# A change to a kernel

A Trainium2 kernel in raw Bass for eight cores. Each change is traced through the code before it is run; then its result is given, and at the end why.

## The inputs

From the reference program:

~~~python
kernel_name = 'mk_seq_postln_d1_jaxref_r4_db0c2b'
~~~

The reference program's inputs, by name, type and shape, before any split over the cores:

~~~text
L0_attn_hidden_states: float32 [2, 2048, 512]
L0_attn_Wq: float32 [512, 512]
L0_attn_bq: float32 [512]
L0_attn_Wk: float32 [256, 512]
L0_attn_bk: float32 [256]
L0_attn_Wv: float32 [256, 512]
L0_attn_bv: float32 [256]
L0_attn_Wo: float32 [512, 512]
L0_attn_bo: float32 [512]
L0_attn_rand_matrix: float32 [16, 32]
L0_ffn_gate_W_packed: int32 [4096, 256]
L0_ffn_gate_scales: float32 [4096, 16]
L0_ffn_up_W_packed: int32 [4096, 256]
L0_ffn_up_scales: float32 [4096, 16]
L0_ffn_down_W_packed: int32 [512, 2048]
L0_ffn_down_scales: float32 [512, 128]
~~~

## The kernel

This version passes the check below. Parts that the changes do not touch are left out, as marked.

~~~python
from contextlib import ExitStack
import concourse.bass as bass
from concourse import mybir
ALU = mybir.AluOpType
ACT = mybir.ActivationFunctionType
AX = mybir.AxisListType
F32 = mybir.dt.float32
F16 = mybir.dt.float16
I32 = mybir.dt.int32
U16 = mybir.dt.uint16
U8 = mybir.dt.uint8
F8 = mybir.dt.float8e5
P = 128
CORES = 8
HID = 512
HEADS = 16
KV_HEADS = 8
GROUP = HEADS // KV_HEADS
D = HID // HEADS
E = D // 2
BATCH = 2
SEQ = 2048
TOKENS = BATCH * SEQ
MLP = 4096
TB = TOKENS // CORES
QUARTERS = SEQ // TB
TT = TB // P
KT = HID // P
KVW = KV_HEADS * D
QKV = HID + 2 * KVW
HALF_HEADS = HEADS // 2
HALF_ROWS = TB // 2
QK_JOBS = (KVW + HID) // P
JOBS_OF = (range(0, 4), range(4, 6))
NORM_HEADS = KV_HEADS + HEADS
FIRST_HEADS = KV_HEADS + HALF_HEADS
UNITS = 2 * TT
CH = 512
CHUNKS = MLP // CH
NT = CH // P
UC = 512
UNIT_KINDS = (("hidden", 0), ("hidden", 1), ("hidden", 2), ("down", 0), ("hidden", 3), ("down", 1))
UPC = len(UNIT_KINDS)
ALL_UNITS = CHUNKS * UPC
UW = 2 * UC
WBUF = UPC * 2 * UW
HALVES = ((0, 0), (0, 1), (1, 0))
W_SCALE = 256.0
X1_SCALE = 1024.0
FFN_SCALE = 256.0
INTER_SCALE = 0.25
G_SCALE = X1_SCALE * FFN_SCALE
FP4_BITS = 2.0 ** 14
LN_EPS = 1e-5
NORM_EPS = 1e-6
TWO_PI = 6.283185307179586
HALF_TURN = 3.1415925
ROUND = 1.5 * 2.0 ** 23
GELU_C = 0.7978845608028654
GELU_A = 0.044715
RSQRT_SEED = float(0x5F3759DF - (2 << 23) - (1 << 31))
WARM_UPS = 10
PAIRS = HALF_HEADS * KV_HEADS
SCORE_SCALE = -2.0 * GROUP / D
SCORE_SHIFT = GROUP * E / D / SCORE_SCALE
O_SCALE = 8.0
ATT_SCALE = SCORE_SCALE / (O_SCALE * W_SCALE)
C_IDENT = 0
C_ONES4 = C_IDENT + P
ONES_AT = FIRST_HEADS - 4
C_SIGN = C_ONES4 + 2 * FIRST_HEADS - 4
C_BIAS = C_SIGN + 1
C_END = C_BIAS + QK_JOBS
S_SUM, S_MEAN, S_SQUARES, S_VAR, S_ROOT, S_STEP, S_DEV, S_VAR64, S_SHIFT, S_EPS, S_END = range(0, 44, 4)
BOTH = ((0, HALF_ROWS), (HALF_ROWS, TB))
HALF_TURNS_FROM = 0
TURNS = ([(0, nt, lo, hi) for lo, hi in BOTH for nt in range(NT)] +
         [(c, nt, 0, TB) for c in range(1, CHUNKS - 1) for nt in range(NT)] +
         [(CHUNKS - 1, nt, 0, TB) for nt in range(HALF_TURNS_FROM)] +
         [(CHUNKS - 1, nt, lo, hi) for lo, hi in BOTH for nt in range(HALF_TURNS_FROM, NT)])
LAST = len(TURNS)
def downs_before(turn):
    return sum((hi - lo) // P for _, _, lo, hi in TURNS[:max(turn, 0)])
def last_turn(chunk, row=None):
    return max(t for t, (c, _, lo, hi) in enumerate(TURNS) if c == chunk and (row is None or lo <= row < hi))
def turn_that_held(turn):
    _, nt, lo, hi = TURNS[turn]
    return max((t for t in range(turn) if TURNS[t][1] == nt and TURNS[t][2] < hi and lo < TURNS[t][3]), default=-1)
def unit_of(chunk, kind, n):
    return chunk * UPC + UNIT_KINDS.index((kind, n))
def units_of_turn(turn):
    return UNIT_PLAN.get(turn, ())
class Own:
    def __init__(self, eng, sem):
        self.eng, self.sem, self.n = eng, sem, 0
    def tick(self, ins):
        ins.then_inc(self.sem, 1)
        self.n += 1
    def wait(self, but=0):
        self.eng.wait_ge(self.sem, self.n - but)
    def done(self, ins):
        self.tick(ins)
        self.wait()
def build(nc, xblk, x_rows, wqkv_d, wo_d, r_d, consts_d, bv_d, bo_d, table_d, codes_d, scales_d, out):
    with ExitStack() as ctx:
        def sb(name, cols, dt=F32):
            return ctx.enter_context(nc.sbuf_tensor(name, [P, cols], dt))
        def sem(name):
            return ctx.enter_context(nc.semaphore(name))
        def carve(t, off, cols, dt=F32):
            size = 2 if t.dtype == F16 else 4
            nbytes = cols * (2 if dt in (F16, U16) else 4)
            v = t[:, off // size:(off + nbytes) // size]
            return v if t.dtype == dt else v.bitcast(dt)
        WCOLS = QKV // 2
        PART = KT * WCOLS
        ZA = sb("zone_a", HALF_HEADS * KV_HEADS * TT * D)
        ZB = sb("zone_b", QK_JOBS * 3 * TB)
        ZC = sb("zone_c", 2 * 2 * PART, F16)
        ZD = sb("zone_d", 4 * HALF_HEADS * KV_HEADS * E)
        W0 = sb("weights_0", WBUF, F16)
        XT = sb("x_transposed", 2 * KT * TB, F16)
        WO = sb("wo_rows", KT * HID)
        XROWS = sb("rows", TT * HID)
        TAB = sb("rotary_table", 2 * TB)
        ANG = sb("angles", 512 + TT * KV_HEADS * E + HALF_HEADS * E)
        V = sb("values", TT * KVW)
        OT = sb("o_transposed", 2 * KT * P)
        CODES = sb("code_ring", 2 * UC, I32)
        SCL = sb("scale_ring", 2 * UC)
        C8 = sb("codes8", 2 * UC, U8)
        BITS = sb("fp4_bits", 2 * UW, U8)
        SIGN = sb("fp4_sign", UW, U8)
# ... lines 134 to 137 left out
        MISC = sb("misc", sum(n for _, n in misc_cols))
# ... lines 139 to 161 left out
        dif = ZD[:, :].rearrange("p (u n) -> p u n", u=4)
        inter = carve(ZD, 0, NT * 2 * TB, F16).rearrange("p (s h n) -> p s h n", s=NT, h=2)
        xt = XT[:, :].rearrange("p (h k n) -> p h k n", h=2, k=KT)
        wo = WO[:, :].rearrange("p (k n) -> p k n", k=KT)
# ... lines 166 to 174 left out
        def heads_of(half):
            return 4 * len(JOBS_OF[half])
        def unit_weights(u, half):
            base = ((u % UPC) * 2 + half) * UW
            return weights[(u // UPC) % 3][:, base:base + UW]
        def hidden_weight(c, m, kt, half, nt):
            base = (kt % 2) * UC + (kt // 2 * 2 + m) * P
            return unit_weights(unit_of(c, "hidden", nt), half)[:, base:base + P]
        def down_weight(c, nt, half):
            return unit_weights(unit_of(c, "down", nt // 2), half)[:, (nt % 2) * UC:(nt % 2 + 1) * UC]
        def two(t, n, cols):
            return t[:, (n % 2) * cols:(n % 2 + 1) * cols]
        def by_nibble(v):
            return v.rearrange("p (n c) -> p n c", n=2)
        bank = [ctx.enter_context(nc.psum_tensor(f"bank{b}", [P, 512], F32))[:, :] for b in range(8)]
# ... lines 190 to 221 left out
        c8_ready, w32_ready = sem("c8_ready"), sem("w32_ready")
# ... lines 223 to 233 left out
        def ge(eng, semaphore, value):
            if value > 0:
                eng.wait_ge(semaphore, value)
        def stat_of(base, of_rows):
            return stat[:, base + of_rows.start:base + of_rows.stop]
        def raw_score(u):
            if u in POOL_UNITS:
                return score[:, u, :]
            at = DVE_UNITS.index(u)
            return score_bank[:, at * PAIRS:(at + 1) * PAIRS]
        def product_operands(n):
            rt, tt = divmod(n, TT)
            half, quarter = divmod(rt, 2)
            shape = [P, HALF_HEADS // 2, KV_HEADS, D]
            heads = slice(quarter * (HALF_HEADS // 2), (quarter + 1) * (HALF_HEADS // 2))
            return (prod[half][:, heads, :, tt, :],
                    raw_score(half * TT + tt).rearrange("p (h g) -> p h g", g=KV_HEADS)[:, heads, :].unsqueeze(3)
                    .to_broadcast(shape),
                    val[:, tt, :].rearrange("p (g d) -> p g d", d=D).unsqueeze(1).to_broadcast(shape))
        def difference_operands(u, queries):
            shape = [P, HALF_HEADS, KV_HEADS, E]
            return (dif[:, u % 4, :].rearrange("p (h g e) -> p h g e", h=HALF_HEADS, g=KV_HEADS),
                    queries.rearrange("p (h e) -> p h e", e=E).unsqueeze(2).to_broadcast(shape),
                    key_angles[:, u % TT, :].rearrange("p (g e) -> p g e", e=E).unsqueeze(1).to_broadcast(shape))
        def differences_by_vector(below):
            return below - sum(1 for u in POOL_DIFFERENCES if u < below)
        def products_by(pool, below):
            order = [n for step, n in (POOL_ORDER if pool else VECTOR_ORDER) if step == "product"]
            return max(i + 1 for i, n in enumerate(order) if n < below)
        @block.sync
        def _(sp):
            def load_weights(c, k):
                sp.dma_start(wraw[:, c, k, :], wqkv_d[c, k]).then_inc(wraw_loaded[c][k], 16)
# ... lines 267 to 272 left out
            def load_unit(u):
                ge(sp, c8_ready, u - 1)
                sp.dma_start(two(CODES, u, UC), codes_d[u]).then_inc(codes_loaded[u % 2], 16)
                ge(sp, w32_ready, u - 1)
                sp.dma_start(two(SCL, u, UC), scales_d[u]).then_inc(scales_loaded[u % 2], 16)
# ... lines 278 to 286 left out
            for rt in range(TT):
                if rt == TT - 1:
                    sp.wait_ge(out_ready, 1)
                else:
                    sp.wait_ge(out_shifted, rt + 1)
                sp.dma_start(out[rt * P:(rt + 1) * P, :], rows[:, rt, :]).then_inc(out_written, 16)
            sp.wait_ge(out_written, 16 * TT)
        @block.gpsimd
        def _(pool):
            def x_low(k):
                pool.wait_ge(x_hi, k + 1)
                nc.gpsimd.tensor_tensor(xt[:, 1, k, :], xs[:, k, :], xt[:, 0, k, :], ALU.subtract).then_inc(x_lo, 1)
            def rows_bias(rt):
                if rt == 0:
                    pool.wait_ge(biases_loaded, 16 * 2)
                    pool.wait_ge(rows_loaded, 16)
                nc.gpsimd.tensor_tensor(rows[:, rt, :], rows[:, rt, :], bo, ALU.add).then_inc(rows_biased, 1)
            for k in range(KT):
                x_low(k)
            def product(n):
                rt, tt = divmod(n, TT)
                pool.wait_ge(score_ready, POOL_UNITS.index(rt // 2 * TT + tt) + 1)
                pool.wait_ge(value_used, tt // 2 + 1)
                to, scores, values = product_operands(n)
                nc.gpsimd.tensor_tensor(to, scores, values, ALU.mult).then_inc(prod_ready_pool, 1)
            def difference(u):
                pool.wait_ge(pool_angles_ready, 1)
                to, of_queries, of_keys = difference_operands(u, pool_queries)
                nc.gpsimd.tensor_tensor(to, of_queries, of_keys, ALU.subtract).then_inc(dif_ready_pool, 1)
            def wo_low(_):
                pool.wait_ge(wo_hi, 1)
                nc.gpsimd.tensor_tensor(wo_halves[:, 1], wo, wo_halves[:, 0], ALU.subtract).then_inc(wo_lo, 1)
            def turned_low(rt):
                pool.wait_ge(ot_kept, rt - TT // 2 + 1)
                nc.gpsimd.tensor_tensor(ot[:, rt % 2, 1, :], ot32[:, rt % 2, :], ot[:, rt % 2, 0, :],
                                        ALU.subtract).then_inc(ot_lo_pool, 1)
            steps = {"wo_low": wo_low, "turned_low": turned_low, "rows_bias": rows_bias, "product": product, "dif": difference}
            for step, n in POOL_ORDER:
                steps[step](n)
        @block.scalar
        def _(act):
            def weights_high(c, k):
                act.wait_ge(wraw_loaded[c][k], 16)
                nc.scalar.activation(wqkv[:, c, 0, k, :], wraw[:, c, k, :], ACT.Copy, scale=W_SCALE).then_inc(wqkv_hi, 1)
            def square(k):
                act.wait_ge(job_ready, k + 1)
                nc.scalar.activation(squares[:, k, :], job[k], ACT.Square, bias=biases[:, k:k + 1]).then_inc(squared, 1)
            def root(half):
                act.wait_ge(norm_summed, half + 1)
                count = heads_of(half)
                nc.scalar.activation(roots[0:count, :], norm_bank[0:count, :], ACT.Sqrt).then_inc(norm_ready, 1)
            def sine(u):
                if u in POOL_DIFFERENCES:
                    act.wait_ge(dif_ready_pool, 1)
                else:
                    act.wait_ge(dif_ready, differences_by_vector(u + 1))
                nc.scalar.activation(dif[:, u % 4, :], dif[:, u % 4, :], ACT.Sin, scale=HALF_TURN).then_inc(sin_ready, 1)
                act.wait_ge(sin_ready, u + 1)
                nc.scalar.activation(dif[:, u % 4, :], dif[:, u % 4, :], ACT.Square).then_inc(sin2_ready, 1)
            def rescore(u):
                act.wait_ge(dif_used, u + 1)
                nc.scalar.activation(score[:, u, :], score[:, u, :], ACT.Copy,
                                     bias=SCORE_SHIFT).then_inc(score_ready, 1)
            def wo_split(k):
                if k == 0:
                    act.wait_ge(wo_loaded, 16)
                    act.wait_ge(value_ready, 2)
                    act.wait_ge(job_ready, QK_JOBS)
                nc.scalar.activation(wo[:, k, :], wo[:, k, :], ACT.Copy, scale=W_SCALE).then_inc(wo_scaled, 1)
                act.wait_ge(wo_scaled, k + 1)
                last = nc.scalar.activation(wo_halves[:, 0, k, :], wo[:, k, :], ACT.Copy)
                if k == KT - 1:
                    last.then_inc(wo_hi, 1)
            def turned(rt):
                act.wait_ge(sum_ready, rt + 1)
                ge(act, att_ready, rt - 1)
                nc.scalar.activation(ot[:, rt % 2, 0, :], row_bank[rt], ACT.Copy, scale=O_SCALE).then_inc(ot_hi, 1)
                if rt >= TT // 2:
                    nc.scalar.activation(ot32[:, rt % 2, :], row_bank[rt], ACT.Copy, scale=O_SCALE).then_inc(ot_kept, 1)
            def keep_high(rt):
                act.wait_ge(tr_ready, rt + 1)
                nc.scalar.activation(xt[:, 0, :, rt * P:(rt + 1) * P], row_bank[rt].rearrange("p (k n) -> p k n", k=KT),
                                     ACT.Copy, scale=X1_SCALE).then_inc(x1_hi, 1)
            def narrow(u):
                act.wait_ge(codes_loaded[u % 2], 16 * (u // 2 + 1))
                ge(act, w32_ready, u - 1)
                nc.scalar.activation(two(C8, u, UC),
                                     two(CODES, u, UC).bitcast(U8).rearrange("p (n four) -> p n four", four=4)[:, :, 0],
                                     ACT.Copy).then_inc(c8_ready, 1)
            def weight_high(u):
                act.wait_ge(w32_ready, u + 1)
                chunk = u // UPC
                if u % UPC == 0:
                    if chunk == 1:
                        act.wait_ge(sum_ready, TT // 2)
                    elif chunk == 2:
                        act.wait_ge(sum_ready, TT)
                    elif chunk >= 3:
                        act.wait_ge(down_ready, downs_before(last_turn(chunk - 3) + 1))
                nc.scalar.activation(unit_weights(u, 0), two(W32, u, UW), ACT.Copy).then_inc(weight_hi, 1)
            def gate_square(t):
                _, _, lo, hi = TURNS[t]
                act.wait_ge(gate_ready, t + 1)
                ge(act, inter_ready, t - 1)
                nc.scalar.activation(zbuf[:, t % 2, lo:hi], gate[t % 2][:, lo:hi], ACT.Square,
                                     scale=GELU_A ** 0.5 / G_SCALE).then_inc(gate_squared, 1)
            def tanh(t):
                _, _, lo, hi = TURNS[t]
                act.wait_ge(z_ready, t + 1)
                nc.scalar.activation(zbuf[:, t % 2, lo:hi], zbuf[:, t % 2, lo:hi], ACT.Tanh,
                                     scale=GELU_C / G_SCALE).then_inc(tanh_ready, 1)
            def spread(n):
                norm, rt = divmod(n, TT)
                act.wait_ge(mean_ready, n + 1)
                nc.scalar.activation(row_bank[rt], rows[:, rt, :], ACT.Square, bias=stat[:, S_MEAN + rt:S_MEAN + rt + 1],
                                     accum_out=stat[:, S_SQUARES + rt:S_SQUARES + rt + 1]).then_inc(spread_ready, 1)
            def deviation(of_rows, norm):
                act.wait_ge(spread_ready, norm * TT + of_rows.stop)
                nc.scalar.activation(stat_of(S_DEV, of_rows), stat_of(S_SQUARES, of_rows), ACT.Sqrt,
                                     bias=stat[:, S_EPS:S_EPS + 1], scale=4.0 / HID).then_inc(deviation_ready, 1)
            def standardise_x1(rt):
                act.wait_ge(x1_shift_ready, 1)
                nc.scalar.activation(rows[:, rt, :], rows[:, rt, :], ACT.Identity, bias=stat[:, S_SHIFT + rt:S_SHIFT + rt + 1],
                                     scale=stat[:, S_ROOT + rt:S_ROOT + rt + 1]).then_inc(x1_ready, 1)
            def standardise(rt):
                act.wait_ge(shift_ready, rt // 2 + 1)
                nc.scalar.activation(rows[:, rt, :], rows[:, rt, :], ACT.Identity, bias=stat[:, S_SHIFT + rt:S_SHIFT + rt + 1],
                                     scale=stat[:, S_ROOT + rt:S_ROOT + rt + 1]).then_inc(out_shifted, 1)
            def inter_high(t):
                _, nt, lo, hi = TURNS[t]
                act.wait_ge(inter_ready, t + 1)
                ge(act, down_ready, downs_before(turn_that_held(t) + 1))
                nc.scalar.activation(inter[:, nt, 0, lo:hi], inter32[:, t % 2, lo:hi], ACT.Copy).then_inc(inter_hi, 1)
            for k in range(KT):
                act.wait_ge(x_loaded[k], 16)
                nc.scalar.activation(xt[:, 0, k, :], xs[:, k, :], ACT.Copy).then_inc(x_hi, 1)
                weights_high(0, k)
            steps = {"square": square, "root": root, "sine": sine, "rescore": rescore, "wo_split": wo_split, "turned": turned,
                     "keep_high": keep_high, "narrow": narrow, "whi": weight_high, "spread": spread, "deviation": lambda half: deviation(range(2 * half, 2 * half + 2), 0), "x1": standardise_x1,
                     "weights_high": lambda k: weights_high(1, k), "prepared": lambda _: act.wait_ge(prepared, 2)}
            for step, n in SCALAR_ORDER:
                steps[step](n)
            for t in range(LAST):
# ... lines 430 to 432 left out
                for u in units:
                    narrow(u)
                gate_square(t)
                for u in units_of_turn(t - 1)[-1:]:
# ... lines 437 to 445 left out
            for rt in (2, 3):
                spread(TT + rt)
                deviation(range(rt, rt + 1), 1)
            standardise(2)
        @block.vector
        def _(dve):
            own = Own(dve, own_sem)
            own_dq = Own(dve, own_dq_sem)
            def weights_low(c, k):
                dve.wait_ge(wqkv_hi, c * KT + k + 1)
                nc.vector.scalar_tensor_tensor(wqkv[:, c, 1, k, :], wraw[:, c, k, :], W_SCALE, wqkv[:, c, 0, k, :],
                                               ALU.mult, ALU.subtract).then_inc(wqkv_lo, 1)
            def prepare(_):
                dve.wait_ge(constants_loaded, 16 * 2)
                nc.vector.tensor_scalar(biases, cst[:, C_BIAS:C_END], W_SCALE, None, ALU.mult).then_inc(prepared, 1)
                nc.vector.tensor_scalar(rdir[:, 4 * E:], rdir[:, 4 * E:], cst[:, C_SIGN:C_SIGN + 1], None,
                                        ALU.mult).then_inc(prepared, 1)
                dve.wait_ge(prepared, 2)
            def rotate(k):
                if k == 0:
                    dve.wait_ge(table_loaded, 16)
                dve.wait_ge(squared, k + 1)
                for c in range(2):
                    last = nc.vector.scalar_tensor_tensor(ring32[k][:, c * TB:(c + 1) * TB], job[k], biases[:, k:k + 1],
                                                          tab[:, c, :], ALU.add, ALU.mult)
                last.then_inc(rotated, 1)
            def value(pair):
                if pair == 0:
                    dve.wait_ge(biases_loaded, 16 * 2)
                dve.wait_ge(value_ready, pair + 1)
                nc.vector.scalar_tensor_tensor(
                    val[:, 2 * pair:2 * pair + 2, :], value_bank[pair].rearrange("p (t n) -> p t n", t=2), 1.0 / W_SCALE,
                    bv.unsqueeze(1).to_broadcast([P, 2, KVW]), ALU.mult, ALU.add).then_inc(value_used, 1)
            def norm_inverse(half):
                dve.wait_ge(norm_turned, half + 1)
                r = norms[half]
                own.done(nc.vector.tensor_scalar(
                    r, norm_bank[:, 0:TT * heads_of(half)].rearrange("p (t n) -> p t n", t=TT),
                    NORM_EPS * W_SCALE, TWO_PI, ALU.max, ALU.mult))
                nc.vector.reciprocal(r, r).then_inc(norm_used, 1)
            def normalise(n):
                half, tiles = (0, slice(2 * n, 2 * n + 2)) if n < 2 else (1, slice(0, TT))
                bank_ = feat[half][n % 2]
                count = tiles.stop - tiles.start
                dve.wait_ge(norm_used, half + 1)
                dve.wait_ge(feat_ready, n + 1)
                mine = ANG[:, 0:512] if half == 0 else bank_
                own.done(nc.vector.tensor_tensor(
                    mine.rearrange("p (t h e) -> p t h e", t=count, e=E),
                    bank_.rearrange("p (t h e) -> p t h e", t=count, e=E),
                    norms[half][:, tiles, :].unsqueeze(3).to_broadcast([P, count, heads_of(half), E]), ALU.mult))
                own.done(nc.vector.tensor_scalar(turns, mine, ROUND, None, ALU.add))
                if half == 0:
                    by_tile = [v.rearrange("p (t n) -> p t n", t=count) for v in (turns, mine, bank_)]
# ... lines 500 to 507 left out
                    if in_bank < count:
                        nc.vector.scalar_tensor_tensor(
                            pool_queries, by_tile[0][:, in_bank, queries], ROUND,
                            by_tile[1][:, in_bank, queries], ALU.subtract, ALU.subtract).then_inc(pool_angles_ready, 1)
                else:
                    own.tick(nc.vector.scalar_tensor_tensor(mine, turns, ROUND, mine, ALU.subtract, ALU.subtract))
                own.wait()
            def difference(u):
                half, tt = divmod(u, TT)
                ge(dve, dif_used, u - 3)
                if half == 0:
                    queries = feat[0][tt // 2].rearrange("p (t n) -> p t n", t=2)[:, tt % 2, KV_HEADS * E:]
                else:
                    queries = feat[1][0].rearrange("p (t n) -> p t n", t=TT)[:, tt, :]
                to, of_queries, of_keys = difference_operands(u, queries)
                nc.vector.tensor_tensor(to, of_queries, of_keys, ALU.subtract).then_inc(dif_ready, 1)
            def scores(u):
                dve.wait_ge(sin2_ready, u + 1)
                if u == DVE_UNITS[0]:
                    dve.wait_ge(value_used, 2)
                nc.vector.tensor_reduce(raw_score(u), dif[:, u % 4, :].rearrange("p (n e) -> p n e", e=E),
                                        AX.X, ALU.add).then_inc(dif_used, 1)
            def product(n):
                rt, tt = divmod(n, TT)
                dve.wait_ge(dif_used, rt // 2 * TT + tt + 1)
                dve.wait_ge(value_used, tt // 2 + 1)
                to, scores, values = product_operands(n)
                nc.vector.scalar_tensor_tensor(to, scores, SCORE_SHIFT, values, ALU.add, ALU.mult).then_inc(prod_ready, 1)
            def mean(of_rows):
                nc.vector.tensor_scalar(stat_of(S_MEAN, of_rows), stat_of(S_SUM, of_rows), -1.0 / HID, None,
                                        ALU.mult).then_inc(mean_ready, len(of_rows))
            def add_to_rows(rt, psum, scale):
                own.tick(nc.vector.scalar_tensor_tensor(rows[:, rt, :], psum, scale, rows[:, rt, :], ALU.mult, ALU.add,
                                                        accum_out=stat[:, S_SUM + rt:S_SUM + rt + 1]))
            def add_attention(rt):
                dve.wait_ge(rows_biased, rt + 1)
                dve.wait_ge(att_ready, rt + 1)
                add_to_rows(rt, row_bank[rt], ATT_SCALE)
                own.wait()
                mean(range(rt, rt + 1))
            def newton_seed(of_rows, norm):
                squares_, y, t, v4 = [stat_of(base, of_rows) for base in (S_SQUARES, S_ROOT, S_STEP, S_VAR)]
                dve.wait_ge(spread_ready, norm * TT + of_rows.stop)
                own.done(nc.vector.tensor_scalar(v4, squares_, 4.0 / HID, 4.0 * LN_EPS, ALU.mult, ALU.add))
                own.tick(nc.vector.tensor_scalar(t.bitcast(I32), v4.bitcast(I32), 1, None, ALU.logical_shift_right))
                own.tick(nc.vector.tensor_scalar(stat_of(S_DEV, of_rows), squares_, 16.0 / HID, 16.0 * LN_EPS, ALU.mult, ALU.add))
                own.wait(but=1)
                own.tick(nc.vector.tensor_scalar(y.bitcast(I32), t.bitcast(I32), -1.0, RSQRT_SEED, ALU.mult, ALU.add))
                own.tick(nc.vector.tensor_scalar(stat_of(S_VAR64, of_rows), squares_, 64.0 / HID, 64.0 * LN_EPS, ALU.mult, ALU.add))
            def newton_step(of_rows, v):
                own.wait()
                for rt in of_rows:
                    y, t = stat[:, S_ROOT + rt:S_ROOT + rt + 1], stat[:, S_STEP + rt:S_STEP + rt + 1]
                    own.tick(nc.vector.tensor_scalar(t, y, y, stat[:, v + rt:v + rt + 1], ALU.mult, ALU.mult))
                for rt in of_rows:
                    y, t = stat[:, S_ROOT + rt:S_ROOT + rt + 1], stat[:, S_STEP + rt:S_STEP + rt + 1]
                    own.wait(but=len(of_rows) - 1)
                    own.tick(nc.vector.scalar_tensor_tensor(y, t, -3.0, y, ALU.add, ALU.mult))
            def inverse_root(of_rows, norm):
                newton_seed(of_rows, norm)
                for v in (S_VAR64, S_DEV, S_VAR):
                    newton_step(of_rows, v)
            def variance(of_rows, norm):
                dve.wait_ge(spread_ready, norm * TT + of_rows.stop)
                own.tick(nc.vector.tensor_scalar(stat_of(S_VAR, of_rows), stat_of(S_SQUARES, of_rows), -4.0 / HID, -4.0 * LN_EPS,
                                                 ALU.mult, ALU.add))
            def refined_root(of_rows, deviations):
                y, t, v4, dev = [stat_of(base, of_rows) for base in (S_ROOT, S_STEP, S_VAR, S_DEV)]
                dve.wait_ge(deviation_ready, deviations)
                own.done(nc.vector.reciprocal(y, dev))
                if len(of_rows) == 1:
                    own.done(nc.vector.tensor_scalar(t, y, y, v4, ALU.mult, ALU.mult))
                else:
                    own.done(nc.vector.tensor_tensor(t, y, y, ALU.mult))
                    own.done(nc.vector.tensor_tensor(t, t, v4, ALU.mult))
                own.done(nc.vector.scalar_tensor_tensor(y, t, 3.0, y, ALU.add, ALU.mult))
            def shift(of_rows):
                return nc.vector.tensor_tensor(stat_of(S_SHIFT, of_rows), stat_of(S_MEAN, of_rows), stat_of(S_ROOT, of_rows),
                                               ALU.mult)
            def standardise(rt):
                return nc.vector.tensor_scalar(rows[:, rt, :], rows[:, rt, :], stat[:, S_MEAN + rt:S_MEAN + rt + 1],
                                               stat[:, S_ROOT + rt:S_ROOT + rt + 1], ALU.add, ALU.mult)
            def first_norm(half):
                of_rows = range(2 * half, 2 * half + 2)
                if half == 0:
                    refined_root(of_rows, 1)
                    shift(of_rows).then_inc(x1_shift_ready, 1)
                else:
                    inverse_root(of_rows, 0)
                    own.wait()
                    for rt in of_rows:
                        standardise(rt).then_inc(x1_ready, 1)
            def add_ffn(of_rows):
                for rt in of_rows:
                    t = last_turn(CHUNKS - 1, rt * P)
                    dve.wait_ge(down_ready, downs_before(t) + rt - TURNS[t][2] // P + 1)
                    add_to_rows(rt, down[rt], 1.0 / (INTER_SCALE * FFN_SCALE))
                own.wait()
                mean(of_rows)
            def last_rows():
                add_ffn(range(2, 3))
                add_ffn(range(3, 4))
                variance(range(2, 3), 1)
                refined_root(range(2, 3), 2)
                shift(range(2, 3)).then_inc(shift_ready, 1)
                variance(range(3, 4), 1)
                refined_root(range(3, 4), 3)
                standardise(3).then_inc(out_ready, 1)
            def turned_low(rt):
                dve.wait_ge(ot_hi, rt + 1)
                nc.vector.scalar_tensor_tensor(ot[:, rt % 2, 1, :], row_bank[rt], O_SCALE, ot[:, rt % 2, 0, :],
                                               ALU.mult, ALU.subtract).then_inc(ot_lo, 1)
            def keep_low(rt):
                dve.wait_ge(x1_hi, rt + 1)
                nc.vector.scalar_tensor_tensor(
                    xt[:, 1, :, rt * P:(rt + 1) * P], row_bank[rt].rearrange("p (k n) -> p k n", k=KT), X1_SCALE,
                    xt[:, 0, :, rt * P:(rt + 1) * P], ALU.mult, ALU.subtract).then_inc(x1_lo, 1)
# ... lines 625 to 640 left out
            def rescale(u):
                own_dq.wait()
                dve.wait_ge(scales_loaded[u % 2], 16 * (u // 2 + 1))
                ge(dve, weight_lo, u - 1)
                nc.vector.scalar_tensor_tensor(
                    by_nibble(two(W32, u, UW)), by_nibble(two(BITS, u, UW).bitcast(F8)), FP4_BITS * FFN_SCALE,
                    two(SCL, u, UC).unsqueeze(1).to_broadcast([P, 2, UC]), ALU.mult, ALU.mult).then_inc(w32_ready, 1)
            def dequantise(u):
                decode(u)
                rescale(u)
            def weight_low(u):
                dve.wait_ge(weight_hi, u + 1)
                nc.vector.tensor_tensor(unit_weights(u, 1), two(W32, u, UW), unit_weights(u, 0),
                                        ALU.subtract).then_inc(weight_lo, 1)
            def inter_low(t):
                _, nt, lo, hi = TURNS[t]
                dve.wait_ge(inter_hi, t + 1)
                nc.vector.tensor_tensor(inter[:, nt, 1, lo:hi], inter32[:, t % 2, lo:hi], inter[:, nt, 0, lo:hi],
                                        ALU.subtract).then_inc(inter_lo, 1)
            nc.vector.memset(warm, 0.0).then_inc(zeroed, 1)
            own.done(nc.vector.memset(stat[:, S_EPS:S_EPS + 1], 4.0 * LN_EPS))
            steps = {"rotate": rotate, "value": value, "norm_inverse": norm_inverse, "norm": normalise, "scores": scores,
                     "product": product, "prepare": prepare, "dif": difference,
                     "weights_low_0": lambda k: weights_low(0, k), "weights_low_1": lambda k: weights_low(1, k),
                     "add": add_attention, "variance": lambda half: variance(range(2 * half, 2 * half + 2), 0), "ln": first_norm,
                     "turned_low": turned_low, "keep_low": keep_low, "dq": dequantise, "wlo": weight_low, "add_ffn": lambda half: add_ffn(range(2 * half, 2 * half + 2)),
                     "seed": lambda _: newton_seed(range(0, 2), 1), "step": lambda v: newton_step(range(0, 2), v),
                     "shift": lambda _: (own.wait(), shift(range(0, 2)).then_inc(shift_ready, 1)), "last_rows": lambda _: last_rows()}
            for step, n in VECTOR_ORDER:
                steps[step](n)
            for t in range(LAST):
                for step, n in VECTOR_EARLY.get(t, ()):
                    steps[step](n)
                _, _, lo, hi = TURNS[t]
                b = t % 2
                units = units_of_turn(t)
                dve.wait_ge(gate_squared, t + 1)
                nc.vector.scalar_tensor_tensor(zbuf[:, b, lo:hi], zbuf[:, b, lo:hi], 1.0, gate[b][:, lo:hi],
                                               ALU.add, ALU.mult).then_inc(z_ready, 1)
                for step, n in VECTOR_BETWEEN.get(t, ()):
                    steps[step](n)
                for u in units[:1]:
                    decode(u)
                for u in units_of_turn(t - 1)[-1:]:
                    weight_low(u)
                dve.wait_ge(tanh_ready, t + 1)
                own.done(nc.vector.scalar_tensor_tensor(gelu[:, b, lo:hi], zbuf[:, b, lo:hi], 1.0, gate[b][:, lo:hi],
                                                        ALU.add, ALU.mult))
                dve.wait_ge(up_ready, t + 1)
                ge(dve, inter_lo, t - 1)
                nc.vector.scalar_tensor_tensor(inter32[:, b, lo:hi], up[b][:, lo:hi], 0.5 * INTER_SCALE / G_SCALE ** 2,
                                               gelu[:, b, lo:hi], ALU.mult, ALU.mult).then_inc(inter_ready, 1)
                for step, n in VECTOR_LATE.get(t, ()):
                    steps[step](n)
                for u in units[:1]:
                    rescale(u)
                inter_low(t)
                for u in units[1:]:
                    decode(u)
                    weight_low(u - 1)
                    rescale(u)
            for step, n in VECTOR_EARLY[LAST]:
                steps[step](n)
        @block.tensor
        def _(pe):
            def warm_up(_):
                pe.wait_ge(zeroed, 1)
                for _ in range(WARM_UPS):
                    nc.tensor.matmul(bank[7], warm[:, 0:P], warm, start=True, stop=True)
            def project_heads(part):
                if part == 1:
                    pe.wait_ge(rotated, len(JOBS_OF[0]))
                for kt in range(KT):
                    pe.wait_ge(x_hi, kt + 1)
                    pe.wait_ge(wqkv_hi, part * KT + kt + 1)
                    if kt == KT - 1:
                        break
                    for a, b in ((0, 0), (1, 0), (0, 1)):
                        if a == 1:
                            pe.wait_ge(wqkv_lo, part * KT + kt + 1)
                        if b == 1:
                            pe.wait_ge(x_lo, kt + 1)
                        for k in JOBS_OF[part]:
                            col = (k - JOBS_OF[part].start) * P
                            nc.tensor.matmul(job[k], wqkv[:, part, a, kt, col:col + P], xt[:, b, kt, :],
                                             start=(kt == 0 and a + b == 0), stop=False)
                for k in JOBS_OF[part]:
                    col = (k - JOBS_OF[part].start) * P
                    for a, b in ((0, 0), (0, 1), (1, 0)):
                        if b == 1:
                            pe.wait_ge(x_lo, KT)
                        if a == 1:
                            pe.wait_ge(wqkv_lo, (part + 1) * KT)
                        last = nc.tensor.matmul(job[k], wqkv[:, part, a, KT - 1, col:col + P], xt[:, b, KT - 1, :],
                                                start=False, stop=a == 1)
                    last.then_inc(job_ready, 1)
            def project_values(pair):
                if pair == 0:
                    pe.wait_ge(wqkv_lo, 2 * KT)
                for t in range(2):
                    tile = (2 * pair + t) * P
                    for kt in range(KT):
                        for a, b in HALVES:
                            last = nc.tensor.matmul(value_bank[pair][:, t * KVW:(t + 1) * KVW], xt[:, a, kt, tile:tile + P],
                                                    wqkv[:, 1, b, kt, WCOLS - KVW:],
                                                    start=(kt == 0 and a + b == 0), stop=(kt == KT - 1 and a == 1))
                last.then_inc(value_ready, 1)
            def sum_squares(half):
                if half == 1:
                    pe.wait_ge(norm_used, 1)
                for s in JOBS_OF[half]:
                    pe.wait_ge(squared, s + 1)
                    at = C_ONES4 + ONES_AT - 4 * (s - JOBS_OF[half].start)
                    last = nc.tensor.matmul(norm_bank[0:heads_of(half), :], cst[:, at:at + heads_of(half)],
                                            squares[:, s, :], start=s == JOBS_OF[half].start,
                                            stop=s == JOBS_OF[half].stop - 1)
                last.then_inc(norm_summed, 1)
            def turn_norms(half):
                pe.wait_ge(norm_ready, half + 1)
                count = heads_of(half)
                for tt in range(TT):
                    last = nc.tensor.transpose(norm_bank[:, tt * count:(tt + 1) * count],
                                               roots[0:count, tt * P:(tt + 1) * P], ident[0:count, 0:count])
                last.then_inc(norm_turned, 1)
            def directions(n):
                half, part = divmod(n, 4)
                tiles = range(2 * (part // 2), 2 * (part // 2) + 2) if half == 0 else range(TT)
                jobs = JOBS_OF[0][2 * (part % 2):2 * (part % 2) + 2] if half == 0 else JOBS_OF[1]
                if n == 0:
                    pe.wait_ge(prepared, 2)
                width = 4 * E * len(JOBS_OF[half])
                per_bank = 512 // width
                for s in jobs:
                    pe.wait_ge(rotated, s + 1)
                    for tt in tiles:
                        at = (tt % per_bank) * width + (s - JOBS_OF[half].start) * 4 * E
                        for c in range(2):
                            last = nc.tensor.matmul(feat[half][tt // per_bank][:, at:at + 4 * E],
                                                    ring32[s][:, c * TB + tt * P:c * TB + (tt + 1) * P],
                                                    rdir[:, c * 4 * E:(c + 1) * 4 * E], start=c == 0, stop=c == 1)
                if half == 1 or part % 2:
                    last.then_inc(feat_ready, 1)
            def sum_heads(rt):
                half, quarter = divmod(rt, 2)
                if rt == 0:
                    pe.wait_ge(value_used, 2)
                if rt == 2:
                    pe.wait_ge(norm_ready, 2)
                if rt == 3:
                    pe.wait_ge(dif_ready, differences_by_vector(UNITS))
                ge(pe, prod_ready, products_by(False, (rt + 1) * TT))
                ge(pe, prod_ready_pool, products_by(True, (rt + 1) * TT))
                for h in range(KT):
                    for g in range(KV_HEADS):
                        last = nc.tensor.matmul(
                            row_bank[rt].rearrange("p (k h j) -> p k h j", k=KT, h=KT)[:, :, h, :],
                            prod[half][:, quarter * KT + h, g, :, :].rearrange("p t d -> p (t d)"), ident,
                            start=(g == 0), stop=(g == KV_HEADS - 1))
                last.then_inc(sum_ready, 1)
            def project_o(rt):
                if rt == 0:
                    pe.wait_ge(wo_lo, 1)
                if rt < TT // 2:
                    pe.wait_ge(ot_lo, rt + 1)
                else:
                    pe.wait_ge(ot_kept, rt - TT // 2 + 1)
                for a, h in HALVES:
                    if a == 1 and rt >= TT // 2:
                        pe.wait_ge(ot_lo_pool, rt - TT // 2 + 1)
                    for kt in range(KT):
                        last = nc.tensor.matmul(row_bank[rt], ot[:, rt % 2, a, kt * P:(kt + 1) * P], wo_halves[:, h, kt, :],
                                                start=(kt == 0 and a + h == 0), stop=(kt == KT - 1 and a == 1))
                last.then_inc(att_ready, 1)
            def turn_x1(rt):
                pe.wait_ge(x1_ready, rt + 1)
                for kt in range(KT):
                    lo = (kt // 2) * 2 * P + kt % 2
                    last = nc.tensor.transpose(row_bank[rt][:, kt * P:(kt + 1) * P], rows[:, rt, lo:lo + 2 * P - 1:2], ident)
                last.then_inc(tr_ready, 1)
            def hidden(ps, m, t):
                c, nt, lo, hi = TURNS[t]
                for kt in range(KT):
                    for a, h in HALVES:
                        last = nc.tensor.matmul(ps[:, lo:hi], hidden_weight(c, m, kt, a, nt), xt[:, h, kt, lo:hi],
                                                start=(kt == 0 and a + h == 0), stop=(kt == KT - 1 and a == 1))
                return last
            def down_product(t):
                c, nt, lo, hi = TURNS[t]
                pe.wait_ge(weight_lo, unit_of(c, "down", nt // 2) + 1)
                pe.wait_ge(inter_lo, t + 1)
                for rt in range(lo // P, hi // P):
                    for a, h in HALVES:
                        last = nc.tensor.matmul(down[rt], inter[:, nt, a, rt * P:(rt + 1) * P], down_weight(c, nt, h),
                                                start=(c == 0 and nt == 0 and a + h == 0),
                                                stop=(c == CHUNKS - 1 and nt == NT - 1 and a == 1))
                    last.then_inc(down_ready, 1)
            steps = {"warm": warm_up, "heads": project_heads, "values": project_values, "norms": sum_squares, "turn_norms": turn_norms,
                     "directions": directions, "sum": sum_heads, "project_o": project_o, "turn_x1": turn_x1}
            for step, n in TENSOR_ORDER:
                steps[step](n)
            for t in range(LAST):
                for step, n in TENSOR_EARLY.get(t, ()):
                    steps[step](n)
                c, nt, lo, hi = TURNS[t]
                pe.wait_ge(weight_lo, unit_of(c, "hidden", nt) + 1)
                if nt == 0:
                    pe.wait_ge(x1_lo, hi // P)
                if t == 0:
                    pe.wait_ge(dif_ready, differences_by_vector(UNITS))
                if t == 1:
                    ge(pe, prod_ready, products_by(False, 4 * TT))
                ge(pe, inter_ready, t - 1)
                hidden(gate[t % 2], 0, t).then_inc(gate_ready, 1)
                hidden(up[t % 2], 1, t).then_inc(up_ready, 1)
                for step, n in TENSOR_BETWEEN.get(t, ()):
                    steps[step](n)
                if t >= 2:
                    down_product(t - 2)
            down_product(LAST - 2)
            down_product(LAST - 1)
POOL_TILES = (0, 1)
POOL_UNITS = tuple(u for u in range(UNITS) if u % TT in POOL_TILES)
DVE_UNITS = tuple(u for u in range(UNITS) if u % TT not in POOL_TILES)
POOL_DIFFERENCES = (3,)
POOL_ORDER = [("dif", 3), ("product", 0), ("product", 1), ("product", 4), ("product", 5), ("rows_bias", 0), ("rows_bias", 1),
              ("rows_bias", 2), ("rows_bias", 3), ("wo_low", 0), ("product", 8), ("product", 9), ("product", 12), ("product", 13), ("turned_low", 2), ("turned_low", 3)]
SCALAR_ORDER = ([("prepared", 0), ("narrow", 0), ("square", 0), ("square", 1), ("square", 2), ("square", 3),
                 ("root", 0)] + [("weights_high", k) for k in range(KT)] +
                [("whi", 0), ("sine", 0), ("sine", 1), ("sine", 2), ("rescore", 0), ("sine", 3), ("rescore", 1),
                 ("square", 4), ("square", 5), ("narrow", 1), ("root", 1)] + [("wo_split", k) for k in range(KT)] + [("sine", 4),
                 ("sine", 5), ("rescore", 4), ("turned", 0), ("sine", 6), ("rescore", 5), ("sine", 7),
                 ("turned", 1), ("narrow", 2), ("spread", 0), ("spread", 1), ("deviation", 0), ("x1", 0), ("x1", 1), ("whi", 1), ("turned", 2),
                 ("narrow", 3), ("whi", 2), ("keep_high", 0), ("keep_high", 1), ("narrow", 4), ("whi", 3),
                 ("turned", 3), ("whi", 4), ("spread", 2)])
SCALAR_EARLY = {0: [("spread", 3)]}
SCALAR_BETWEEN = {2: [("keep_high", 2), ("keep_high", 3)], LAST - 2: [("spread", 4), ("spread", 5)]}
VECTOR_ORDER = ([("weights_low_0", k) for k in range(KT)] + [("prepare", 0), ("dq", 0)] +
                [("rotate", k) for k in range(4)] + [("weights_low_1", k) for k in range(KT)] +
                [("norm_inverse", 0), ("norm", 0), ("dif", 0), ("dif", 1), ("norm", 1), ("dif", 2), ("value", 0),
                 ("scores", 0), ("scores", 1), ("value", 1), ("scores", 2), ("product", 2),
                 ("rotate", 4), ("rotate", 5), ("scores", 3), ("product", 3),
                 ("product", 6), ("product", 7), ("norm_inverse", 1),
                 ("norm", 2), ("dif", 4), ("dif", 5), ("dif", 6), ("dif", 7), ("scores", 4), ("scores", 5),
                 ("turned_low", 0), ("scores", 6), ("product", 10), ("scores", 7), ("turned_low", 1), ("product", 11), ("product", 14),
                 ("product", 15), ("add", 0), ("add", 1), ("variance", 0), ("wlo", 0), ("ln", 0), ("dq", 1), ("dq", 2),
                 ("wlo", 1), ("keep_low", 0), ("keep_low", 1), ("dq", 3), ("wlo", 2), ("dq", 4), ("wlo", 3), ("add", 2),
                 ("wlo", 4), ("add", 3)])
VECTOR_EARLY = {1: [("ln", 1)], 3: [("keep_low", 2), ("keep_low", 3)], LAST - 2: [("add_ffn", 0)], LAST - 1: [("seed", 0)],
                LAST: [("step", S_VAR), ("shift", 0), ("last_rows", 0)]}
VECTOR_BETWEEN = {LAST - 1: [("step", S_VAR64)]}
VECTOR_LATE = {LAST - 1: [("step", S_DEV)]}
TENSOR_ORDER = ([("warm", 0), ("heads", 0), ("norms", 0), ("directions", 0), ("turn_norms", 0), ("directions", 1),
                 ("directions", 2), ("directions", 3), ("values", 0), ("values", 1), ("heads", 1), ("norms", 1),
                 ("directions", 4), ("turn_norms", 1), ("sum", 0), ("sum", 1), ("project_o", 0), ("project_o", 1),
                 ("sum", 2), ("turn_x1", 0), ("turn_x1", 1), ("sum", 3), ("project_o", 2), ("project_o", 3)])
TENSOR_EARLY = {}
TENSOR_BETWEEN = {2: [("turn_x1", 2), ("turn_x1", 3)]}
FIRST_UNITS = 5
UNIT_PLAN = {}
for _turn in range(LAST):
    _next = FIRST_UNITS + sum(len(v) for v in UNIT_PLAN.values())
    _count = 2 if _turn >= 2 * NT and _turn % 2 == 0 else 0 if _turn in (1, 2) else 1
    UNIT_PLAN[_turn] = tuple(range(_next, min(_next + _count, ALL_UNITS)))
ROW_SHAPE = (BATCH, TT, HEADS // TT, QUARTERS, SEQ // HEADS // QUARTERS, HID)
def by_token(a):
    n = a.shape[-1]
    return a.reshape(-1, TB // 16, 4, TT, n).transpose(0, 3, 2, 1, 4).reshape(-1, TB, n)
def host_constants():
    import numpy as np
    c = np.zeros((P, C_END), np.float32)
    c[:, C_IDENT:C_IDENT + P] = np.eye(P, dtype=np.float32)
    for h in range(4):
        c[D * h:D * h + D, C_ONES4 + ONES_AT + h] = 1.0
    c[:, C_SIGN] = np.where(np.arange(P) % D < E, 1.0, -1.0)
    inv = np.float32(1.0) / np.power(np.float32(10000.0), np.arange(0, D, 2, dtype=np.float32) / np.float32(D))
    freqs = np.arange(SEQ, dtype=np.float32)[:, None] * inv.astype(np.float32)[None, :]
    emb = by_token(np.concatenate([freqs, freqs], axis=-1).astype(np.float64))
    tab = np.stack([np.cos(emb), np.sin(emb)]).astype(np.float32)
    tab = np.tile(tab.transpose(1, 3, 0, 2), (1, 4, 1, 1)).reshape(QUARTERS, P, 2 * TB)
    return c, tab
def kernel(**inputs):
    import numpy as np
    import concourse.bacc as bacc
    from concourse.bass_utils import run_bass_kernel_spmd
    a = {k.split("_", 1)[1]: np.asarray(val) for k, val in inputs.items()}
    x = a["attn_hidden_states"].reshape(TOKENS, HID)
    consts, tables = host_constants()
    consts[:, C_BIAS:C_BIAS + 2] = a["attn_bk"].reshape(2, P).T
    consts[:, C_BIAS + 2:C_END] = a["attn_bq"].reshape(4, P).T
    rt = a["attn_rand_matrix"].T
    rdir = np.zeros((P, 2, 4 * E), np.float32)
    for h in range(4):
        rdir[D * h:D * h + D, 0, h * E:(h + 1) * E] = rt
        rdir[D * h:D * h + D, 1, h * E:(h + 1) * E] = np.concatenate([rt[E:], rt[:E]])
    x_rows = x.reshape(ROW_SHAPE).transpose(0, 3, 1, 2, 4, 5).reshape(CORES, TT, P, HID)
    wqkv = np.concatenate([a["attn_Wk"], a["attn_Wq"], a["attn_Wv"]])
    wqkv = wqkv.T.reshape(KT, P, 2, QKV // 2).transpose(2, 0, 1, 3)
    wo = a["attn_Wo"].T.reshape(KT, P, HID).transpose(1, 0, 2).reshape(P, KT * HID)
    xblk = by_token(x).transpose(0, 2, 1)
    xblk = xblk.reshape(CORES, KT, P, TB).transpose(0, 2, 1, 3).reshape(CORES, P, KT * TB)
    order = np.arange(CH).reshape(2, P, 2).transpose(0, 2, 1).reshape(CH)
    blocks_of = np.arange(2 * P).reshape(2, P) // E
    codes = np.empty((CHUNKS, UPC, P, UC), np.int32)
    scales = np.empty((CHUNKS, UPC, P, UC), np.float32)
    for c in range(CHUNKS):
        for u, (kind, n) in enumerate(UNIT_KINDS):
            if kind == "hidden":
                picked = c * CH + order[n * P:(n + 1) * P]
                both = [(a[f"ffn_{name}_W_packed"][picked], a[f"ffn_{name}_scales"][picked]) for name in ("gate", "up")]
                codes[c, u] = np.stack([w.reshape(P, 2, P) for w, _ in both], 2).transpose(3, 1, 2, 0).reshape(P, UC)
                scales[c, u] = np.stack([s[:, blocks_of] for _, s in both], 2).transpose(3, 1, 2, 0).reshape(P, UC)
            else:
                codes[c, u] = a["ffn_down_W_packed"][:, c * 2 * P + n * P:][:, :P].T
                scales[c, u] = a["ffn_down_scales"][:, c * CH // 32:][:, blocks_of[n]].T
    codes = codes.reshape(ALL_UNITS, P, UC)
    scales = scales.reshape(ALL_UNITS, P, UC)
    shared = {"wqkv": wqkv, "wo": wo, "rdir": rdir.reshape(P, 8 * E), "consts": consts, "bv": a["attn_bv"],
              "bo": a["attn_bo"], "codes": codes, "scales": scales}
    shared = {k: np.ascontiguousarray(val) for k, val in shared.items()}
    in_maps = [dict(shared, xblk=np.ascontiguousarray(xblk[i]), x_rows=np.ascontiguousarray(x_rows[i]),
                    table=np.ascontiguousarray(tables[i % QUARTERS])) for i in range(CORES)]
    nc = bacc.Bacc("TRN2", target_bir_lowering=False, num_devices=CORES)
    names = ("xblk", "x_rows", "wqkv", "wo", "rdir", "consts", "bv", "bo", "table", "codes", "scales")
    args = [nc.dram_tensor(k, in_maps[0][k].shape, mybir.dt.from_np(in_maps[0][k].dtype), kind="ExternalInput").ap()
            for k in names]
    out = nc.dram_tensor("out", (TB, HID), F32, kind="ExternalOutput").ap()
    build(nc, *args, out)
    r = run_bass_kernel_spmd(nc, in_maps, core_ids=list(range(CORES)))
    y = np.stack([r.results[i]["out"] for i in range(CORES)])
    y = y.reshape(BATCH, QUARTERS, TT, HEADS // TT, SEQ // HEADS // QUARTERS, HID)
    return y.transpose(0, 2, 3, 1, 4, 5).reshape(BATCH, SEQ, HID)
~~~

## The check

Each version is built for the chip and then run in the instruction-level simulator with its race detector on. The run must end, and the outputs must be finite and agree with the reference within bounds. A version can fail by a data race, a semaphore race, a deadlock, NaN or inf, wrong values, a read of memory that it has not written, or a refusal by the build. The simulator fills memory that was never written with NaN and refuses most reads of bytes that still belong to an earlier tile.

## Change 1, to the kernel above

~~~diff
--- before.py
+++ after.py
@@ -869,9 +869,9 @@
                 [("whi", 0), ("sine", 0), ("sine", 1), ("sine", 2), ("rescore", 0), ("sine", 3), ("rescore", 1),
                  ("square", 4), ("square", 5), ("narrow", 1), ("root", 1)] + [("wo_split", k) for k in range(KT)] + [("sine", 4),
                  ("sine", 5), ("rescore", 4), ("turned", 0), ("sine", 6), ("rescore", 5), ("sine", 7),
-                 ("turned", 1), ("narrow", 2), ("spread", 0), ("spread", 1), ("deviation", 0), ("x1", 0), ("x1", 1), ("whi", 1), ("turned", 2),
-                 ("narrow", 3), ("whi", 2), ("keep_high", 0), ("keep_high", 1), ("narrow", 4), ("whi", 3),
-                 ("turned", 3), ("whi", 4), ("spread", 2)])
+                 ("turned", 1), ("narrow", 2), ("spread", 0), ("spread", 1), ("deviation", 0), ("x1", 0), ("x1", 1), ("whi", 1),
+                 ("turned", 2), ("keep_high", 0), ("keep_high", 1), ("narrow", 3), ("whi", 2), ("turned", 3), ("narrow", 4),
+                 ("whi", 3), ("spread", 2)])
 SCALAR_EARLY = {0: [("spread", 3)]}
 SCALAR_BETWEEN = {2: [("keep_high", 2), ("keep_high", 3)], LAST - 2: [("spread", 4), ("spread", 5)]}
 VECTOR_ORDER = ([("weights_low_0", k) for k in range(KT)] + [("prepare", 0), ("dq", 0)] +
@@ -882,9 +882,8 @@
                  ("product", 6), ("product", 7), ("norm_inverse", 1),
                  ("norm", 2), ("dif", 4), ("dif", 5), ("dif", 6), ("dif", 7), ("scores", 4), ("scores", 5),
                  ("turned_low", 0), ("scores", 6), ("product", 10), ("scores", 7), ("turned_low", 1), ("product", 11), ("product", 14),
-                 ("product", 15), ("add", 0), ("add", 1), ("variance", 0), ("wlo", 0), ("ln", 0), ("dq", 1), ("dq", 2),
-                 ("wlo", 1), ("keep_low", 0), ("keep_low", 1), ("dq", 3), ("wlo", 2), ("dq", 4), ("wlo", 3), ("add", 2),
-                 ("wlo", 4), ("add", 3)])
+                 ("product", 15), ("add", 0), ("add", 1), ("wlo", 0), ("variance", 0), ("ln", 0), ("dq", 1), ("dq", 2),
+                 ("wlo", 1), ("keep_low", 0), ("keep_low", 1), ("dq", 3), ("wlo", 2), ("add", 2), ("wlo", 3), ("add", 3)])
 VECTOR_EARLY = {1: [("ln", 1)], 3: [("keep_low", 2), ("keep_low", 3)], LAST - 2: [("add_ffn", 0)], LAST - 1: [("seed", 0)],
                 LAST: [("step", S_VAR), ("shift", 0), ("last_rows", 0)]}
 VECTOR_BETWEEN = {LAST - 1: [("step", S_VAR64)]}
@@ -895,11 +894,11 @@
                  ("sum", 2), ("turn_x1", 0), ("turn_x1", 1), ("sum", 3), ("project_o", 2), ("project_o", 3)])
 TENSOR_EARLY = {}
 TENSOR_BETWEEN = {2: [("turn_x1", 2), ("turn_x1", 3)]}
-FIRST_UNITS = 5
+FIRST_UNITS = 4
 UNIT_PLAN = {}
 for _turn in range(LAST):
     _next = FIRST_UNITS + sum(len(v) for v in UNIT_PLAN.values())
-    _count = 2 if _turn >= 2 * NT and _turn % 2 == 0 else 0 if _turn in (1, 2) else 1
+    _count = 2 if _turn >= 2 * NT and _turn % 2 == 0 else 0 if _turn == 1 else 1
     UNIT_PLAN[_turn] = tuple(range(_next, min(_next + _count, ALL_UNITS)))
 ROW_SHAPE = (BATCH, TT, HEADS // TT, QUARTERS, SEQ // HEADS // QUARTERS, HID)
 def by_token(a):
~~~

### Trace

1. The hunks in order.
 a. `SCALAR_ORDER` tail: `keep_high` 0 and 1 move ahead of `narrow` 3; `turned` 3 moves ahead of `narrow` 4 and `whi` 3; `("whi", 4)` is removed; `("narrow", 4)` stays. Touched: CODES, C8, W32, the weights, XT, OT, `row_bank`, `c8_ready`, `weight_hi`, `x1_hi`.
 b. `VECTOR_ORDER` tail: `wlo` 0 goes before `variance` 0; `dq` 4 and `wlo` 4 are removed; `add` 2 goes before `wlo` 3. Touched: `w32_ready`, `weight_lo`, `stat`, BITS, SCL.
 c. `FIRST_UNITS` goes from 5 to 4.
 d. The zero-count turns become only turn 1, so turn 2 now takes one unit.

2. The unit plan by hand. Before: turn 0 (5), turns 1 and 2 empty, turn 3 (6), turn 4 (7), up to turn 7 (10), turn 8 (11, 12). After: turn 0 (4), turn 1 empty, turn 2 (5), turn 3 (6), turn 4 (7), turn 7 (10), turn 8 (11, 12). From turn 3 on the plans are equal, the last units included. Only units 4 and 5 moved: 4 from the prologue to turn 0, and 5 from turn 0 to turn 2.

3. Prologue order on Vector. `dq` 1 needs narrow 1, which is long past. `dq` 2 needs `weight_lo` >= 1, given by `wlo` 0. `wlo` 1 needs `weight_hi` 2, and `whi` 1 on Scalar waits for `w32_ready` >= 2, from `dq` 1. `dq` 3 needs narrow 3 and `weight_lo` >= 2. Narrow 3 waits for `w32_ready` >= 2 and now follows `keep_high` 0 and 1, which wait for `tr_ready` 1 and 2. Those transposes follow `x1` 0 and 1 and `sum` 2, which wait on none of these. `wlo` 0 ahead of `variance` 0 needs only `whi` 0, placed much earlier. No cycle is found.

4. Does `add` 2 before `wlo` 3 close a cycle? `add` 2 waits for `att_ready` 3, from `project_o(2)`, which needs `ot_kept` 1 from `turned(2)` and then `ot_lo_pool` 1. `turned(2)` precedes narrow 3 on Scalar and waits only for `sum_ready` 3 and `att_ready` 1. `wlo` 3 needs `whi` 3, which waits for `w32_ready` 4 from `dq` 3. Before it stands `turned(3)`, on `sum_ready` 4 and `att_ready` 2. `spread` 2 waits for `mean_ready` 3, given by `add` 2. The chain has no back edge.

5. Is each weight ready at its consumer? Hidden 3 is unit 4 and is read at turn 3 behind `pe.wait_ge(weight_lo, 5)`. Vector rescales unit 4 in turn 0 and runs `weight_low(4)` in turn 1. Down 0 is unit 3, and `wlo` 3 gives `weight_lo` 4 before turn 2's `down_product(0)`. Down 1 is unit 5, first read by `down_product(2)` in turn 4; its low half is made in turn 3. TensorE turns 0 and 1 use units 0 and 1. Nothing starves here. The Scalar call of `weight_high` in the loop lies in a left-out part after `for u in units_of_turn(t - 1)[-1:]:`.

6. Now count the narrows. The scalar prologue still holds `narrow` 0, 1, 2, 3 and 4. The loop does `for u in units: narrow(u)` before `gate_square(t)`. The assignment of `units` on Scalar is among lines 430 to 432, left out. Could it exclude unit 4? In the passing version the prologue narrowed 0 to 4, and unit 5 stood only in turn 0. Turn 1 was empty and the next turn with a unit was 3. Vector decodes unit 5 in turn 0, so Scalar had to obtain it from turn 0's own plan. The name matches `units = units_of_turn(t)` in the Vector loop. With the new plan, turn 0 gives (4,), so `narrow(4)` runs twice. The prologue kept an entry whose partners `dq` 4, `wlo` 4 and `whi` 4 left.

7. What does the second `narrow(4)` do to the counter? Each narrow does `.then_inc(c8_ready, 1)`. After the first `narrow(4)` the value is 5; after the second it is 6 although only units 0 to 4 are narrowed; after `narrow(5)` it is 7. From there the count stays one ahead of the units.

8. Who relies on that count? `load_unit(u)` does `ge(sp, c8_ready, u - 1)` and then loads `two(CODES, u, UC)`, slot u % 2. The wait is meant to say that unit u - 2, in the same slot, has been read. For u = 6 it is `c8_ready` >= 5, met by the first `narrow(4)`. The preceding scale load of unit 5 asks `w32_ready` >= 4, which `dq` 3 in the prologue gives. The DMA of unit 6 then writes CODES slot 0.

9. Is the second `narrow(4)` ordered before that DMA? It reads CODES slot 0 in turn 0, after `whi` 3, `spread` 2 and the early `spread` 3. Its waits are `codes_loaded[0]` >= 48, already met by units 0, 2 and 4, and `w32_ready` >= 3. SP waits for nothing that this second read increments before it writes. So the DMA write and the ACT read of the same bytes are unordered. The Trainium skill's DMA page gives the completion semaphore as the only ordering of landed data, and the 48 awaited here does not cover the fourth load.

10. The next load is worse. `load_unit(7)` needs `c8_ready` >= 6, met by the second `narrow(4)` in turn 0. In front of it the scales of unit 6 need `w32_ready` >= 5, from `rescale(4)` in turn 0. It then overwrites CODES slot 1, which still holds unit 5. `narrow(5)` runs only in turn 2, waits for `codes_loaded[1]` >= 48, met by units 1, 3 and 5, and reads while or after unit 7 lands. That would also give down-projection weights made of the wrong codes. A middle case, u = 12: the wait for 11 is met by `narrow(9)`, while slot 0 still holds unit 10.

11. Does C8 suffer as well? The second `narrow(4)` rewrites C8 slot 0. Vector decodes unit 4 in turn 0 after `dve.wait_ge(gate_squared, 1)`, and `gate_square(0)` follows the narrow in the strict FIFO of ScalarE. `decode` is left out, but the printed wait already places it after the rewrite. The former user of the slot, unit 2, is covered by `w32_ready` >= 3. C8 is not where it breaks.

12. SCL is guarded by `w32_ready`, which gets one increment per unit in order, so scales stay correct. A hang from the surplus is not visible: every `c8_ready` wait is a lower bound and the surplus only releases it sooner.

13. Weighing. The order changes and the plan close without a cycle. The fault is the retained `("narrow", 4)` beside `FIRST_UNITS = 4`: a duplicate narrow and a count one too high, leaving SP's CODES loads unordered against ACT's reads, first on slot 0 between unit 6's DMA and the second `narrow(4)`. Wrong values would follow later from units 4 and 5, but the unordered access is met first with the race detector on. The forecast is a data race on the code ring; wrong values are the second possibility.

Verdict before the run: it fails with a data race (chance of passing: 3 in 100).

### Result

The version failed with a data race.

~~~text
RaceCondition: Single-core race (core 0)
READ(code_ring) without proper synchronization with prior op WRITE(code_ring) that updates codes_loaded_0 to 64, but this READ only waited on codes_loaded_0 >= 48. The prior op is SDMA packets on HWDGE queue of SP (qSPDynamicHW) engines 0,1,2,3,4,5,6,7,8,9,10,11,12,13,14,15 (#31 on engine 0).
Prior Instruction I-92 :  SP DMACopy wait:S[c8_ready]>=5 out=[dt.int32@code_ring_set:[[1024, 128], [1, 512]]] in=[dt.int32@codes_set+393216:[[512, 128], [1, 512]]] queue=qSPDynamicHW mode=Copy oob_is_err=True cce_op=AluOpType.bypass single_packet=False ant_dge_precooked=True  update:S[codes_loaded_0]+=16
Current Instruction I-467 : ACT Activation wait:S[w32_ready]>=3 out=[dt.uint8@codes8_set:[[1024, 128], [1, 512]]] in=[dt.uint8@code_ring_set:[[4096, 128], [4, 512]], 0, 1, 0] func=ActivationFunctionType.Copy  update:S[c8_ready]++1
~~~

## Trying a fix

Steps 6 to 9 found it. I-92 is SP's codes load of unit 6, waiting for c8_ready >= 5; I-467, with w32_ready >= 3, is turn 0's second narrow(4). The retained ("narrow", 4) must go, so each unit counts once.

~~~diff
--- before.py
+++ after.py
@@ -871,5 +871,5 @@
                  ("sine", 5), ("rescore", 4), ("turned", 0), ("sine", 6), ("rescore", 5), ("sine", 7),
                  ("turned", 1), ("narrow", 2), ("spread", 0), ("spread", 1), ("deviation", 0), ("x1", 0), ("x1", 1), ("whi", 1),
-                 ("turned", 2), ("keep_high", 0), ("keep_high", 1), ("narrow", 3), ("whi", 2), ("turned", 3), ("narrow", 4),
+                 ("turned", 2), ("keep_high", 0), ("keep_high", 1), ("narrow", 3), ("whi", 2), ("turned", 3),
                  ("whi", 3), ("spread", 2)])
 SCALAR_EARLY = {0: [("spread", 3)]}
~~~

The prologue then narrows units 0 to 3 and turn 0 narrows unit 4, so c8_ready reaches 5 only after that read and unit 6 cannot land early. Unit 7 likewise waits for narrow(5) in turn 2. Vector decodes unit 4 behind gate_squared 1, and its low half comes in turn 1, before turn 3 needs it. No cycle appears. The remaining risk lies in the moved prologue steps and the left-out Scalar loop lines, and it looks small. Chance of passing: 89 in 100.

The patched version passed the check.

The pass confirms that the duplicate narrow was the fault of I-92 and I-467, and that the reordered prologue and shifted unit plan bring no second fault that the check finds; the patched version was not run on a chip. The patch cures: each unit is narrowed once and no wait is added. It gives up only the early narrowing of unit 4 and keeps the rest of the change.

## Why change 1 failed

A wait on a count of finished reads protects a slot only while its threshold cannot be reached before the read that it guards; the threshold u - 1 here assumes that each unit adds one. Before the change, unit 4 was narrowed in the prologue alone, so `c8_ready` at u - 1 meant that unit u - 2 had been read. This comes from the code's `ge(sp, c8_ready, u - 1)`.

A chip could be harmed. The Trainium skill's DMA page makes the full completion count the sign that data has landed, so the late read may take unit 6's codes, and later narrows may also meet a newer unit's codes. Not run.

The trace in hindsight. Steps 6 to 9 decided it. The message prints the two waits; the duplicate and the surplus count are read from the code and agree with it. Step 6 rested on the left-out `units` line; the failure and then the pass bear its reading out. Step 10's second overwrite, unit 7 over unit 5 in slot 1, follows from the code, but the failing run stopped before showing it. The absence of a cycle in steps 3 and 4 is supported by the pass of the patched version, which keeps those orders and differs from the failing one only in the deleted entry.

To carry over. When a change moves a unit of work from a prologue list to a loop plan, check that no engine's prologue list keeps an entry for that unit which the loop now runs again, and recount any semaphore whose value stands for how many units were consumed.
